# A change to a kernel

A Trainium2 kernel in Tile. Each change is traced through the code before it is run; then its result is given, and at the end why.

## The inputs

From the reference program:

~~~python
kernel_name = 'mk_recurrent_d2_jaxref_r8_9585d6'
~~~

The reference program's inputs, by name, type and shape:

~~~text
L0_attn_x: float32 [4, 512, 128]
L0_attn_Wq: float32 [128, 1024]
L0_attn_Wk: float32 [128, 1024]
L0_attn_Wv: float32 [128, 1024]
L0_attn_Wo: float32 [1024, 128]
L0_attn_betas: float32 [1, 16, 1, 64]
L0_attn_memory0: float32 [1, 16, 64, 64]
L0_attn_z0: float32 [1, 16, 1, 64]
L0_ffn_Wr: float32 [128, 8]
L0_ffn_Wg: float32 [8, 128, 64]
L0_ffn_Wu: float32 [8, 128, 64]
L0_ffn_Wd: float32 [8, 64, 128]
L0_ffn_Sg: float32 [128, 128]
L0_ffn_Su: float32 [128, 128]
L0_ffn_Sd: float32 [128, 128]
L0_ffn_expert_bias: float32 [8]
L1_attn_Wq: float32 [128, 128]
L1_attn_bq: float32 [128]
L1_attn_Wk: float32 [128, 128]
L1_attn_bk: float32 [128]
L1_attn_Wv: float32 [128, 128]
L1_attn_bv: float32 [128]
L1_attn_Wo: float32 [128, 128]
L1_attn_bo: float32 [128]
L1_attn_phase_modulators: float32 [16, 16]
L1_attn_interference_weights: float32 [16]
L1_ffn_wg1: float32 [128, 32]
L1_ffn_bg1: float32 [32]
L1_ffn_wg2: float32 [32, 8]
L1_ffn_w_in: float32 [8, 128, 256]
L1_ffn_w_out: float32 [8, 256, 128]
~~~

## The kernel

This version passes the check below. Parts that the changes do not touch are left out, as marked.

~~~python
import math
from contextlib import ExitStack
import numpy as np
import concourse.bass as bass
import concourse.tile as tile
from concourse import bass_isa, mybir
from concourse.masks import make_identity
from concourse._compat import with_exitstack
F32 = mybir.dt.float32
I32 = mybir.dt.int32
BF16 = mybir.dt.bfloat16
U32 = mybir.dt.uint32
# ... lines 13 to 15 left out
PSUM = bass.MemoryType.PSUM
P = 128
B, S, D = 4, 512, 128
NT = 16
EPS = 1e-5
H0, DK, LSEG = 16, 64, 64
NEG = -1e30
SUM_MIN, SUM_MAX = 1e-25, 1e30
CUT = 600.0
NE, F0 = 8, 64
HF, G1 = 256, 32
H1, D1, WL = 16, 8, 16
WC = 8
KERR = 2.7e-18 * 1000000.0
SCALE1 = 1.0 / math.sqrt(D1)
COS_IS_ONE = 2.0**-13
A = 0.325
# ... lines 33 to 40 left out
def channel_weights():
    s = LIMIT * np.cos((np.arange(161) + 0.5) * np.pi / 161)
    a = (1 - np.cos((np.arange(81) + 0.5) * np.pi / 81)) / 2
    parts = [np.exp(f * A * s) for f in (1, 2, 3)] + [s * s, s, np.ones_like(s)]
    c = np.linalg.lstsq(np.stack(parts, 1), np.exp(np.outer(s, a)), rcond=1e-15)[0]
    return np.polynomial.chebyshev.chebfit(2 * a - 1, c.T, POLY).T
def bc(ap, axis, n):
    shape = list(ap.shape)
    return ap.unsqueeze(axis).to_broadcast(shape[:axis] + [n] + shape[axis:])
class Kernel:
# ... lines 51 to 55 left out
    def load_first(self, pool, pool_attn):
# ... lines 57 to 60 left out
        self.wr = pool.tile([P, NE], F32, name="wr")
        nc.gpsimd.dma_start(out=self.wr, in_=i["L0_ffn_Wr"])
        self.ebias = pool.tile([P, NE], F32, name="ebias")
        nc.gpsimd.dma_start(out=self.ebias, in_=i["L0_ffn_expert_bias"].partition_broadcast(P))
        self.sg = pool.tile([P, 128], F32, name="sg")
        nc.gpsimd.dma_start(out=self.sg, in_=i["L0_ffn_Sg"])
        self.su = pool.tile([P, 128], F32, name="su")
        nc.gpsimd.dma_start(out=self.su, in_=i["L0_ffn_Su"])
        self.sd = pool.tile([P, D], F32, name="sd")
        nc.gpsimd.dma_start(out=self.sd, in_=i["L0_ffn_Sd"])
        self.wg = pool.tile([P, NE, F0], F32, name="wg")
        nc.sync.dma_start(out=self.wg, in_=i["L0_ffn_Wg"].rearrange("e d f -> d e f"))
        self.wu = pool.tile([P, NE, F0], F32, name="wu")
        nc.sync.dma_start(out=self.wu, in_=i["L0_ffn_Wu"].rearrange("e d f -> d e f"))
        self.wd = pool.tile([P, NE // 2, D], F32, name="wd")
# ... lines 76 to 89 left out
        be = i["L0_attn_betas"][0, :, 0].rearrange("(hp a p) v -> a p hp v", a=2, p=2)
# ... lines 91 to 97 left out
    def load_memory(self, pool):
# ... lines 99 to 106 left out
        for p in range(2):
            half = slice(p * 64, p * 64 + 64)
# ... lines 109 to 113 left out
        for a in range(2):
            half = self.cap[a * 64 : a * 64 + 64, a, :]
            nc.gpsimd.memset(half, CUT)
            nc.gpsimd.affine_select(
                out=half, in_=half, pattern=[[1, LSEG]], compare_op=ALU.is_ge, fill=NEG,
                base=0, channel_multiplier=-1,
            )
    def load_memory_any(self, pool):
# ... lines 122 to 125 left out
        for p in range(2):
            half = slice(p * 64, p * 64 + 64)
# ... lines 128 to 132 left out
        for p in range(2):
            half = self.mask[p * 64 : p * 64 + 64, :]
            nc.gpsimd.affine_select(
                out=half, in_=half, pattern=[[-1, LSEG]], compare_op=ALU.is_ge,
                fill=NEG, base=0, channel_multiplier=1,
            )
    def load_second_any(self, pool, keep):
        nc, i = self.nc, self.i
        for w in ("q", "k"):
# ... lines 142 to 149 left out
            for h in range(4):
                nc.gpsimd.dma_start(out=bt[h * 32 : h * 32 + D1, :], in_=bsrc[h])
            self.w1[w], self.b1[w] = t, bt
        self.wv = pool.tile([P, D], F32, name="l1wv")
        nc.sync.dma_start(out=self.wv, in_=i["L1_attn_Wv"])
        self.bv = pool.tile([P, D], F32, name="l1bv")
        nc.gpsimd.dma_start(out=self.bv, in_=i["L1_attn_bv"].partition_broadcast(P))
        self.w1["o"] = keep.tile([P, D], F32, name="l1wo")
        nc.sync.dma_start(out=self.w1["o"], in_=i["L1_attn_Wo"])
    def load_second(self, pool):
        nc, i = self.nc, self.i
        self.w1, self.b1, self.wt, self.bt = {}, {}, {}, {}
        for w in ("q", "k", "v"):
            self.w1[w] = pool.tile([P, D], F32, name=f"l1w{w}")
            nc.sync.dma_start(out=self.w1[w], in_=i[f"L1_attn_W{w}"])
            flat = pool.tile([P, D], F32, name=f"l1b{w}f")
            nc.gpsimd.dma_start(out=flat, in_=i[f"L1_attn_b{w}"].partition_broadcast(P))
            self.wt[w] = pool.tile([P, D], F32, name=f"l1w{w}t")
            self.bt[w] = pool.tile([P, D], F32, name=f"l1b{w}t")
            for to, src in ((self.wt[w], self.w1[w]), (self.bt[w], flat)):
                nc.gpsimd.tensor_copy(
                    to.rearrange("p (m r d) -> p m r d", m=4, r=4),
                    src.rearrange("p (r m d) -> p m r d", m=4, r=4),
                )
            if w != "v":
                self.b1[w] = pool.tile([P, 1], F32, name=f"l1b{w}")
                nc.gpsimd.dma_start(out=self.b1[w], in_=i[f"L1_attn_b{w}"].unsqueeze(1))
        self.b1["o"] = pool.tile([P, D], F32, name="l1bo")
        nc.gpsimd.dma_start(out=self.b1["o"], in_=i["L1_attn_bo"].partition_broadcast(P))
        self.pm = pool.tile([P, WL, H1], F32, name="pm")
        nc.gpsimd.dma_start(
            out=self.pm, in_=i["L1_attn_phase_modulators"].partition_broadcast(P)
        )
        self.iw = pool.tile([P, WL], F32, name="iw")
        nc.gpsimd.dma_start(
            out=self.iw, in_=i["L1_attn_interference_weights"].partition_broadcast(P)
        )
        self.pm_hw = pool.tile([P, 2], F32, name="pm_hw")
        self.iw_hw = pool.tile([P, 1], F32, name="iw_hw")
        phases = i["L1_attn_phase_modulators"].rearrange("w (q m o) -> o q w m", o=2, q=4)
        self.wo_rep = pool.tile([P, 4, D], F32, name="wo_rep")
        nc.gpsimd.memset(self.wo_rep, 0.0)
        wo = i["L1_attn_Wo"].rearrange("(q u d) f -> q d u f", u=4, q=4)
        for q in range(4):
            for o in range(2):
                rows = slice(o * 64 + q * WL, o * 64 + (q + 1) * WL)
                nc.gpsimd.dma_start(out=self.pm_hw[rows], in_=phases[o, q])
                nc.gpsimd.dma_start(
                    out=self.iw_hw[rows], in_=i["L1_attn_interference_weights"].unsqueeze(1)
                )
            for j in range(3):
                at = q * 32 + j * 9
                nc.sync.dma_start(out=self.wo_rep[at : at + D1], in_=wo[q])
    def load_experts(self, pool):
        nc, i = self.nc, self.i
        self.wg1 = pool.tile([P, G1], F32, name="wg1")
        nc.gpsimd.dma_start(out=self.wg1, in_=i["L1_ffn_wg1"])
        self.bg1 = pool.tile([G1, 1], F32, name="bg1")
        nc.gpsimd.dma_start(out=self.bg1, in_=i["L1_ffn_bg1"].unsqueeze(1))
        self.wg2 = pool.tile([G1, NE], F32, name="wg2")
        nc.gpsimd.dma_start(out=self.wg2, in_=i["L1_ffn_wg2"])
        self.w_in = pool.tile([P, NE, HF], F32, name="w_in")
        nc.sync.dma_start(out=self.w_in, in_=i["L1_ffn_w_in"].rearrange("e d h -> d e h"))
        self.w_out = pool.tile([P, NE, 2, D], F32, name="w_out")
        nc.sync.dma_start(
# ... lines 215 to 242 stand in the diff
        top = pool.tile([P, NT, 8], F32, name=f"top{layer}")
        idx = pool.tile([P, NT, 8], U32, name=f"idx{layer}")
        for n in range(NT):
            nc.vector.max(top[:, n, :], vals[:, n, :])
            nc.vector.max_index(idx[:, n, :], top[:, n, :], vals[:, n, :])
        idf = pool.tile([P, NT, 2], F32, name=f"idf{layer}")
        nc.vector.tensor_copy(idf, idx[:, :, 0:2])
        at = []
        for k in range(2):
            m = pool.tile([P, NT, NE], F32, name=f"at{layer}_{k}")
            nc.vector.tensor_tensor(
                m, bc(self.iota, 1, NT), bc(idf[:, :, k], 2, NE), ALU.is_equal
            )
            at.append(m)
        return top, at
    def pin(self, ins):
        return self.tc.keep_in_program_order(ins)
    def mm1(self, *args, **kw):
        return self.pin(self.nc.tensor.matmul(*args, **kw))
    def act1(self, *args, **kw):
# ... lines 263 to 335 stand in the diff
        self.sums0 = self.late.tile([P, 2, 2, 4], F32, name="sums0")
        nc.vector.memset(self.sums0, 1.0)
        with tc.tile_pool(name="a0", bufs=2) as pool, tc.tile_pool(
            name="a0p", bufs=1, space=PSUM
        ) as psum:
            nc.scalar.activation(self.gate, self.gate, AF.Sigmoid)
            gate2 = pool.tile([P, 4, 2, DK], F32, name="gate2", bufs=1)
            nc.vector.tensor_scalar(gate2, self.gate, -1.0, 1.0, ALU.mult, ALU.add)
            vone = []
            for k in range(3):
                t = pool.tile([P, 4, 2, DK + 1], F32, name=f"vone{k}", bufs=1)
                nc.gpsimd.memset(t[:, :, :, DK : DK + 1], 1.0)
                vone.append(t)
            qkv, attT, seg = {}, {}, {}
            def wide(name):
                return psum.tile([P, 2, S], F32, name=name, tag="w", bufs=3)
            def narrow(name):
                return psum.tile([P, S], F32, name=name, tag="t", bufs=2)
            def project(h):
                if h >= 2 * B:
                    return []
                qkv[h] = dst = [
                    pool.tile([P, 32, 64], F32, name=f"pj{h}_{wi}", tag=f"pj{wi}")
                    for wi in range(3)
                ]
                def chunk(wi, cq):
                    ps = narrow(f"pp{h}_{wi}_{cq}").rearrange("p (c k) -> p c k", c=4)
                    for c4 in range(4):
                        c = cq * 4 + c4
                        for p in range(2):
                            self.mm1(
                                ps[halves[p], c4, :],
                                lhsT=self.wqkv[wi][:, c * 64 : c * 64 + 64],
                                rhs=xnT[:, h * 2 + p, :], start=True, stop=True,
                            )
                    view = dst[wi].rearrange("d k (t c) -> d (k t) c", c=16)
                    self.act1(
                        view[:, :, cq * 4 : cq * 4 + 4], ps.rearrange("d c k -> d k c"), AF.Copy
# ... lines 374 to 380 left out
            def scores(n):
                q, k = blocks(n, 0), blocks(n, 1)
                ps = wide(f"sc{n}").rearrange("p x (hp c) -> p x hp c", hp=4)
                for hp in range(4):
                    for p in range(2):
                        two = slice(2 * hp, 2 * hp + 2)
                        self.mm1(
# ... lines 388 to 392 left out
                self.vec1(nc.vector.tensor_tensor(
                    e.rearrange("p x hp c -> p (x hp) c"),
                    ps.rearrange("p x hp c -> p (x hp) c"),
                    bc(self.cap.rearrange("p a j -> p (a j)"), 1, 8), ALU.min,
                ))
                self.act1(e, e, AF.Exp, scale=1.0 / math.sqrt(DK))
# ... lines 399 to 439 left out
            def memory(n):
                mz, sq = self.mz[(n % 8 + 1) % 2 + 1 if n % 8 else 0], seg[n][0]
                ps = wide(f"mm{n}")
                for hp in range(4):
                    for a in range(2):
                        at = hp % 2 * 130
# ... lines 446 to 454 left out
            def update(n):
# ... lines 456 to 465 left out
                for p in range(2):
                    half = halves[p]
# ... lines 468 to 472 left out
                for p in range(2):
                    half = halves[p]
# ... lines 475 to 479 left out
            def attend(n):
                e, v = seg[n]["e"], vone[n % 3]
                ps = wide(f"dot{n}")
                for hp in range(4):
                    for p in range(2):
                        at = (hp % 2 * 2 + p) * (DK + 1)
# ... lines 486 to 489 left out
                sums = pool.tile([P, 2, 4], F32, name=f"rd{n}", tag="rd")
# ... lines 491 to 510 left out
            def output(h):
# ... lines 512 to 520 left out
                sg = pool.tile([P, 2, D], F32, name=f"sg{h}", tag="sg")
# ... lines 522 to 569 left out
    def ffn1(self, xnT, between=()):
        nc, tc = self.nc, self.tc
        between = list(between)
        g1 = self.top.tile([P, NT, D], F32, name="g1", tag="g")
        with tc.tile_pool(name="f1", bufs=1) as pool, tc.tile_pool(
            name="f1p", bufs=1, space=PSUM
        ) as psum:
            lp = psum.tile([P, NT, NE], F32, name="lp1", tag="lp")
            for b in range(B):
                pg = psum.tile([P, 4, P], F32, name=f"pgr{b}", tag="ph", bufs=3)
# ... lines 580 to 598 left out
            top, at = self.top_two(pool, pb, 1)
# ... lines 600 to 602 left out
            nc.vector.tensor_add(gw, gw, at[1])
            acc = pool.tile([P, NT, D], F32, name="acc1")
            done = None
            for b in range(B):
                toks = xnT[:, b * 4 : b * 4 + 4, :]
                for e in range(NE):
# ... lines 609 to 611 left out
                    h = pool.tile([P, 2, 4, P], F32, name=f"h1_{b}_{e}", tag="h", bufs=3)
                    for c in range(2):
                        ph = psum.tile([P, 4, P], F32, name=f"ph{b}_{e}_{c}", tag="ph", bufs=3)
                        nc.tensor.matmul(
                            ph, lhsT=self.w_in[:, e, c * P : (c + 1) * P], rhs=toks,
# ... lines 617 to 619 left out
                    eo = psum.tile([P, 4, D], F32, name=f"eo1_{b}_{e}", tag="eo", bufs=3)
                    for k in range(4):
                        for c in range(2):
                            nc.tensor.matmul(
                                eo[:, k, :], lhsT=h[:, c, k, :], rhs=self.w_out[:, e, c, :],
                                start=(c == 0), stop=(c == 1),
                            )
                    for k in range(4):
                        n = b * 4 + k
                        if e == 0:
                            nc.vector.tensor_scalar_mul(
                                acc[:, n, :], eo[:, k, :], gw[:, n, e : e + 1]
                            )
                        else:
                            nc.vector.scalar_tensor_tensor(
                                acc[:, n, :], eo[:, k, :], gw[:, n, e : e + 1], acc[:, n, :],
                                ALU.mult, ALU.add,
                            )
            for b in range(B):
                nc.scalar.activation(
                    g1[:, b * 4 : b * 4 + 4, :], acc[:, b * 4 : b * 4 + 4, :], AF.Silu
                )
        return g1
    def cos_turns(self, out, turns, tmp):
        nc = self.nc
        nc.vector.tensor_scalar(tmp, turns, 0.25, MAGIC, ALU.add, ALU.add)
        nc.vector.scalar_tensor_tensor(tmp, tmp, MAGIC, turns, ALU.subtract, ALU.subtract)
        nc.scalar.activation(out, tmp, AF.Sin, bias=self.half_pi[: out.shape[0]], scale=-TWO_PI)
    def scales1(self, pool, keep):
        nc = self.nc
        nc.vector.tensor_scalar_mul(self.pm, self.pm, 1.0 / (2.0 * math.pi))
        tmp = pool.tile([P, WL, H1], F32, name="pmt")
        self.cos_turns(self.pm, self.pm, tmp)
        self.scl = keep.tile([P, H1, WL], F32, name="scl")
        nc.vector.scalar_tensor_tensor(
            self.scl.rearrange("p h w -> p w h"), self.pm, SCALE1, self.pm, ALU.mult, ALU.mult
        )
        nc.vector.tensor_scalar_mul(self.iw, self.iw, 1.0 / WL)
    def chebyshev(self, pool, a2, name):
        nc = self.nc
        rows, n = a2.shape
        t = pool.tile([rows, POLY + 1, n], F32, name=f"t{name}")
        nc.vector.memset(t[:, 0], 1.0)
        nc.vector.tensor_scalar_add(t[:, 1], a2, -1.0)
        for k in range(2, POLY + 1):
            nc.vector.scalar_tensor_tensor(
                t[:, k], t[:, 1], 2.0, t[:, k - 1], ALU.mult, ALU.mult
            )
            nc.vector.tensor_sub(t[:, k], t[:, k], t[:, k - 2])
        return t
    def mixing1(self, pool, keep):
        nc = self.nc
        w = channel_weights()
        self.to_den = keep.tile([P, 2, 4, 4, WL], F32, name="to_den")
        self.to_mix = keep.tile([P, 2, 2, 4, 32], F32, name="to_mix")
        nc.gpsimd.memset(self.to_mix, 0.0)
        self.diag = keep.tile([P, 4, 4], F32, name="diag")
        r = pool.tile([P, 1], F32, name="r")
        for q in range(4):
            nc.gpsimd.iota(
                r[q * 32 : q * 32 + 32], pattern=[[0, 1]], base=0, channel_multiplier=1,
                allow_small_or_imprecise_dtypes=True,
            )
        of = {}
        for each in (32, WL, D1):
            m = pool.tile([P, 4], F32, name=f"of{each}")
            nc.gpsimd.memset(m, 1.0)
            for at in range(0, P, each * 4):
                part = m[at : at + each * 4]
                nc.gpsimd.affine_select(
                    out=part, in_=part, pattern=[[-each, 4]], compare_op=ALU.is_ge, fill=0.0,
                    base=0, channel_multiplier=1,
                )
                nc.gpsimd.affine_select(
                    out=part, in_=part, pattern=[[each, 4]], compare_op=ALU.is_ge, fill=0.0,
                    base=each - 1, channel_multiplier=-1,
                )
            of[each] = m
        self.count = keep.tile([P, 4, 4], F32, name="count")
        nc.gpsimd.memset(self.count, 0.0)
        nc.gpsimd.memset(self.count[64:65, 2], 1.0)
        nc.vector.tensor_scalar_mul(self.count[0:32, 1], of[D1][0:32], SCALE1)
        nc.vector.tensor_scalar_mul(self.count[32:64, 0], of[D1][32:64], SCALE1**2)
        for at in range(0, P, 32):
            rows = slice(at, at + 32)
            nc.vector.tensor_scalar_mul(
                self.count[rows, 3], of[D1][rows], SCALE1**2 * (1.0 if at == 96 else 2.0)
            )
        cw = pool.tile([P, 6, POLY + 1], F32, name="cw")
        for j in range(6):
            for k in range(POLY + 1):
                nc.gpsimd.memset(cw[:, j, k : k + 1], float(w[j, k]))
        a2 = pool.tile([P, H1 * WL], F32, name="a2")
        nc.vector.tensor_scalar_mul(a2, self.scl.rearrange("p h w -> p (h w)"), 2.0 / SCALE1)
        t = self.chebyshev(pool, a2, "hw")
        for x in range(2):
            own = pool.tile([P, POLY + 1], F32, name=f"own{x}")
            for j in range(3):
                sel = pool.tile([P, 1], F32, name=f"sel{x}_{j}")
                nc.vector.tensor_scalar(sel, r, 9.0 * j + 8.0, None, ALU.is_equal)
                if j == 0:
                    nc.vector.tensor_scalar_mul(own, cw[:, 3 * x], sel)
                else:
                    nc.vector.scalar_tensor_tensor(
                        own, cw[:, 3 * x + j], sel, own, ALU.mult, ALU.add
                    )
            acc = pool.tile([P, H1 * WL], F32, name=f"acc_{x}")
            nc.vector.tensor_scalar_mul(acc, t[:, 0], own[:, 0:1])
            for k in range(1, POLY + 1):
                nc.vector.scalar_tensor_tensor(
                    acc, t[:, k], own[:, k : k + 1], acc, ALU.mult, ALU.add
                )
            nc.vector.tensor_tensor(
                self.to_den[:, x], acc.rearrange("p (q u w) -> p u q w", u=4, q=4),
                bc(bc(of[32], 1, 4), 3, WL), ALU.mult,
# ... lines 735 to 740 left out
        nc.vector.scalar_tensor_tensor(b2, turns, 2.0, turns, ALU.mult, ALU.mult)
        t = self.chebyshev(pool, b2, "u")
        c = pool.tile([P, 6, 2], F32, name="c6")
        part = pool.tile([P, 6, 2], F32, name="c6p")
        for k in range(POLY + 1):
            nc.vector.tensor_tensor(
                part if k else c, bc(cw[:, :, k], 2, 2), bc(t[:, k], 1, 6), ALU.mult
            )
            if k:
                nc.vector.tensor_add(c, c, part)
        nc.vector.tensor_scalar(c, c, self.iw_hw, 1.0 / WL, ALU.mult, ALU.mult)
        for x in range(2):
            for j in range(3):
                ch = pool.tile([P, 2, 4], F32, name=f"ch{x}_{j}")
                nc.vector.tensor_tensor(
                    ch, bc(c[:, 3 * x + j], 2, 4), bc(of[WL], 1, 2), ALU.mult
                )
                nc.vector.tensor_copy(
                    self.to_mix[:, x, :, :, 9 * j : 9 * j + D1], bc(ch, 3, D1)
                )
    def begin1(self):
        nc, keep = self.nc, self.keep1
        self.bounds = keep.tile([P, 2 * B * H1 + 2], F32, name="bounds")
        self.feat = keep.tile([P, 16, ROWS1 + P], F32, name="feat")
        nc.gpsimd.memset(self.feat[:, :, ROWS1 - 1 : ROWS1], 1.0)
        self.sets1 = []
        for k in range(2):
            strip = keep.tile([P, 4, H1, STRIP], F32, name=f"strip{k}")
            nc.gpsimd.memset(strip, 0.0)
            nc.gpsimd.memset(strip[:, :, :, 26:27], 1.0)
            lin = keep.tile([P, 2, 4, 4, 32], F32, name=f"lin{k}")
            nc.gpsimd.memset(lin, 0.0)
            self.sets1.append((strip, lin))
# ... lines 774 to 777 left out
    def prepare1(self, b, xnT):
        nc, pool, psum = self.nc, self.a1q, self.a1qp
        toks = xnT[:, b * 4 : b * 4 + 4, :]
        strip, lin = self.sets1[b % 2]
        norms = self.bounds[:, 0 : 2 * B * H1].rearrange("p (a b h) -> p a b h", a=2, b=B)
        now = self.now1[b] = {"strip": strip, "lin": lin}
        def tokens(w):
# ... lines 785 to 792 left out
            def rest(ps):
# ... lines 794 to 820 left out
                for d in range(1, 5):
                    at = ROWS1 + 32 * (d - 1)
# ... lines 823 to 838 left out
        def project(w):
# ... lines 840 to 843 left out
            def rest(ps):
# ... lines 845 to 852 left out
                dram = now["parts" + w] = self.a1d.tile(
                    [H1, 2, 4, D1, S], BF16, name=f"{w}d{b}", tag=f"{w}d"
                )
                for k in range(3):
                    part = pool.tile([P, S], BF16, name=f"part{w}{b}_{k}", tag=f"part{k}")
                    nc.gpsimd.tensor_copy(part, t)
                    if k < 2:
                        left = pool.tile([P, S], F32, name=f"left{w}{b}_{k}", tag="left", bufs=2)
# ... lines 861 to 893 left out
    def operands1(self, b, m):
        nc, now = self.nc, self.now1[b]
# ... lines 896 to 901 left out
    def features1(self, b, m):
# ... lines 903 to 909 left out
        for d in range(1, 5):
            rows = slice(d * 32 - 32, d * 32)
# ... lines 912 to 915 left out
        now, psum = self.now1[b], self.a1p
# ... lines 917 to 930 left out
        psum = self.a1p
# ... lines 932 to 948 left out
        psum = self.a1p
# ... lines 950 to 971 left out
        nc, psum = self.nc, self.a1p
# ... lines 973 to 992 left out
        with tc.tile_pool(name="a1", bufs=2) as self.a1, tc.tile_pool(
            name="a1p", bufs=1, space=PSUM
        ) as self.a1p:
# ... lines 996 to 1027 left out
                    self.acc = psum.tile([P, S], F32, name=f"acc{b}_{m}", tag="acc")
# ... lines 1029 to 1118 left out
        with tc.tile_pool(name="a0c", bufs=2) as pool, tc.tile_pool(
            name="a0cp", bufs=2, space=PSUM
        ) as psum:
# ... lines 1122 to 1148 left out
                        sg = pool.tile([P, D], F32, name=f"sg{n}", tag="sg")
# ... lines 1150 to 1182 left out
        sc = psum.tile([P, 8, 64], F32, name=f"sc{name}", tag="sd")
# ... lines 1184 to 1255 left out
        dot = psum.tile([P, 4, 2, DK], F32, name=f"dot{name}", tag="sd")
# ... lines 1257 to 1274 left out
    def project1_any(self, xnT, keep):
        nc, tc = self.nc, self.tc
        self.qk = {}
        with tc.tile_pool(name="p1", bufs=1) as pool, tc.tile_pool(
            name="p1p", bufs=1, space=PSUM
        ) as psum:
            for w in ("q", "k"):
                t = keep.tile([P, 4, NT, P], F32, name=f"l1{w}T")
                for u in range(4):
                    for b in range(B):
# ... lines 1285 to 1289 left out
                        nc.scalar.activation(
                            t[:, u, b * 4 : b * 4 + 4, :], ps, AF.Identity,
                            bias=self.b1[w][:, u : u + 1],
# ... lines 1293 to 1305 left out
    def attn1_any(self, g1):
        nc, tc = self.nc, self.tc
        tag = "c"
        with tc.tile_pool(name=f"a1{tag}", bufs=2) as pool, tc.tile_pool(
# ... lines 1310 to 1328 left out
    def head1(self, pool, psum, name, n, b, h, comb):
        nc = self.nc
        u, rows = h // 4, slice((h % 4) * 32, (h % 4) * 32 + D1)
        ps = psum.tile([P, S], F32, name=f"s{name}", tag="s")
        nc.tensor.matmul(
            ps, lhsT=self.qk["q"][rows, u, n, :],
            rhs=self.qk["k"][rows, u, b * 4 : b * 4 + 4, :], start=True, stop=True,
        )
        acc = pool.tile([P, S], F32, name=f"acc{name}", tag="acc")
        for w0 in range(0, WL, WC):
            part = f"{name}_{w0}"
            ex = pool.tile([P, WC, S], F32, name=f"ex{part}", tag="ex", bufs=3)
            den = pool.tile([P, WC], F32, name=f"den{part}", tag="den")
            scl = self.scl[:, h, w0 : w0 + WC]
            nc.vector.tensor_tensor(ex, bc(ps, 1, WC), bc(scl, 2, S), ALU.mult)
            tu = pool.tile([P, WC, S], F32, name=f"tu{part}", tag="tu", bufs=1)
            tm = pool.tile([P, WC, S], F32, name=f"tm{part}", tag="tm", bufs=1)
            nc.scalar.activation(
                tu, ex, AF.Square, scale=math.sqrt(KERR / (2.0 * math.pi))
            )
            self.cos_turns(tu, tu, tm)
            nc.vector.tensor_mul(ex, ex, tu)
            nmx = pool.tile([P, WC], F32, name=f"nmx{part}", tag="nmxc")
            nc.vector.tensor_reduce(nmx, ex, AX.X, ALU.max, negate=True)
            for w in range(WC):
                nc.scalar.activation(
                    ex[:, w, :], ex[:, w, :], AF.Exp, bias=nmx[:, w : w + 1],
                    accum_out=den[:, w : w + 1],
                )
            nc.vector.reciprocal(den, den)
            nc.vector.tensor_mul(den, den, self.iw[:, w0 : w0 + WC])
            for w in range(WC):
                if w0 + w == 0:
                    nc.vector.tensor_scalar_mul(acc, ex[:, w, :], den[:, w : w + 1])
                else:
                    nc.vector.scalar_tensor_tensor(
                        acc, ex[:, w, :], den[:, w : w + 1], acc, ALU.mult, ALU.add
                    )
        pt = psum.tile([P, 4, P], F32, name=f"pt{name}", tag="pt")
        for k in range(4):
            nc.tensor.transpose(pt[:, k, :], acc[:, k * P : (k + 1) * P], self.ident)
        aT = pool.tile([P, 4, P], F32, name=f"aT{name}", tag="aT")
        nc.scalar.copy(aT, pt)
        pav = psum.tile([P, D1], F32, name=f"pav{name}", tag="o")
        for k in range(4):
            nc.tensor.matmul(
                pav, lhsT=aT[:, k, :],
                rhs=self.v[:, b * 4 + k, h * D1 : (h + 1) * D1],
                start=(k == 0), stop=(k == 3),
            )
        nc.vector.tensor_copy(comb[:, h * D1 : (h + 1) * D1], pav)
    def run(self):
        nc, tc, ctx = self.nc, self.tc, self.ctx
        self.top = ctx.enter_context(tc.tile_pool(name="top", bufs=1))
        self.eps = self.top.tile([P, 1], F32, name="eps")
        nc.vector.memset(self.eps, EPS)
        self.half_pi = self.top.tile([P, 1], F32, name="half_pi")
        nc.vector.memset(self.half_pi, math.pi / 2.0)
        self.ident = self.top.tile([P, P], F32, name="ident")
        make_identity(nc, self.ident)
        self.iota = self.top.tile([P, NE], F32, name="iota")
        nc.gpsimd.iota(
            self.iota, pattern=[[1, NE]], base=0, channel_multiplier=0,
            allow_small_or_imprecise_dtypes=True,
        )
        self.x = self.top.tile([P, NT, D], F32, name="x")
        late = self.late = ctx.enter_context(tc.tile_pool(name="late", bufs=1))
        with tc.tile_pool(name="wf1", bufs=1) as wf1:
# ... lines 1397 to 1413 stand in the diff
            ) as psum:
                xnT = self.layernorm(pool, psum, 1)
            second = ExitStack()
            keep, prep, prepp, dram = (
                tc.tile_pool(name="a1k", bufs=1, side="right"),
                tc.tile_pool(name="a1q", bufs=1, side="right"),
                tc.tile_pool(name="a1qp", bufs=1, space=PSUM, side="right"),
                tc.tile_pool(name="a1d", bufs=2, space=bass.MemoryType.DRAM),
            )
            self.keep1, self.a1q, self.a1qp, self.a1d = map(
                second.enter_context, (keep, prep, prepp, dram)
            )
            self.begin1()
            first = [
# ... lines 1428 to 1433 stand in the diff
        over = nc.values_load(flag[0:1, 0:1], min_val=0, max_val=1)
        with tc.If(over > 0):
            self.run_any()
    def run_any(self):
        tc = self.tc
        with tc.tile_pool(name="wf1c", bufs=1) as wf1:
            self.load_experts(wf1)
# ... lines 1441 to 1451 stand in the diff
            ) as psum:
                xnT = self.layernorm(pool, psum, 3)
            g1 = self.ffn1(xnT)
        with tc.tile_pool(name="keep", bufs=1) as keep:
            with tc.tile_pool(name="l2c", bufs=1) as pool:
                self.load_second_any(pool, keep)
                self.project1_any(xnT, keep)
            self.attn1_any(g1)
@with_exitstack
def kernel_body(ctx: ExitStack, tc: tile.TileContext, ins: dict, out: bass.AP):
    Kernel(ctx, tc, ins, out).run()
_OUTS = [((4, 512, 128), "float32")]
def kernel(**inputs):
    import numpy as _np
    import concourse.bacc as _bacc
    from concourse.bass_utils import run_bass_kernel_spmd as _run
    nc = _bacc.Bacc("TRN2", target_bir_lowering=False, num_devices=1)
    arrays, args = {}, {}
    for name in inputs:
        a = _np.ascontiguousarray(inputs[name])
        arrays[f"in_{name}_dram"] = a
        args[name] = nc.dram_tensor(
# ... lines 1474 to 1479 left out
    with tile.TileContext(nc) as tc:
        kernel_body(tc, args, out)
    r = _run(nc, [arrays], core_ids=[0])
    return r.results[0]["out_0_dram"]
~~~

## The check

Each version is built for the chip and then run in the instruction-level simulator with its race detector on. The run must end, and the outputs must be finite and agree with the reference within bounds. A version can fail by a data race, a semaphore race, a deadlock, NaN or inf, wrong values, a read of memory that it has not written, or a refusal by the build. The simulator fills memory that was never written with NaN and refuses most reads of bytes that still belong to an earlier tile. Tile gives a tile its slot at its first write; tiles of one tag take their slots in the order in which the code first writes them, while other ready work may be reordered; a deadlock over slots is found when the kernel is built.

## Change 1, to the kernel above

~~~diff
--- before.py
+++ after.py
@@ -215,28 +215,35 @@
             out=self.w_out,
             in_=i["L1_ffn_w_out"].rearrange("e (c p) d -> p e c d", p=P),
         )
+    def norm_sums(self, pool, mv, layer, tiles):
+        nc = self.nc
+        for n in tiles:
+            st = pool.tile([P, 6], F32, name=f"st{layer}_{n}", tag="st", bufs=3)
+            self.vec1(nc.vector.bn_stats(st, self.x[:, n, :]))
+            self.vec1(nc.vector.bn_aggr(mv[:, n, :], st))
+    def norm_scale(self, mv, rstd, tiles):
+        self.act1(rstd[:, tiles], mv[:, tiles, 1], AF.Sqrt, bias=self.eps)
+        self.vec1(self.nc.vector.reciprocal(rstd[:, tiles], rstd[:, tiles]))
+    def normed(self, pool, mv, rstd, layer, n):
+        xn = pool.tile([P, D], F32, name=f"xn{layer}_{n}", tag="xn", bufs=4)
+        self.vec1(self.nc.vector.tensor_scalar(
+            xn, self.x[:, n, :], mv[:, n, 0:1], rstd[:, n : n + 1], ALU.subtract, ALU.mult
+        ))
+        return xn
     def layernorm(self, pool, psum, layer):
         nc = self.nc
         mv = pool.tile([P, NT, 2], F32, name=f"mv{layer}")
-        for n in range(NT):
-            st = pool.tile([P, 6], F32, name=f"st{layer}_{n}", tag="st", bufs=3)
-            nc.vector.bn_stats(st, self.x[:, n, :])
-            nc.vector.bn_aggr(mv[:, n, :], st)
         rstd = pool.tile([P, NT], F32, name=f"rstd{layer}")
-        nc.scalar.activation(rstd, mv[:, :, 1], AF.Sqrt, bias=self.eps)
-        nc.vector.reciprocal(rstd, rstd)
+        self.norm_sums(pool, mv, layer, range(NT))
+        self.norm_scale(mv, rstd, slice(0, NT))
         xnT = self.top.tile([P, NT, P], F32, name=f"xnT{layer}", tag="xnT")
         for b in range(B):
             pt = psum.tile([P, 4, P], F32, name=f"lnt{layer}_{b}", tag="t", bufs=2)
             for k in range(4):
-                n = b * 4 + k
-                xn = pool.tile([P, D], F32, name=f"xn{layer}_{n}", tag="xn", bufs=4)
-                nc.vector.tensor_scalar(
-                    xn, self.x[:, n, :], mv[:, n, 0:1], rstd[:, n : n + 1],
-                    ALU.subtract, ALU.mult,
-                )
-                nc.tensor.transpose(pt[:, k, :], xn, self.ident)
-            nc.scalar.copy(xnT[:, b * 4 : b * 4 + 4, :], pt)
+                self.pin(nc.tensor.transpose(
+                    pt[:, k, :], self.normed(pool, mv, rstd, layer, b * 4 + k), self.ident
+                ))
+            self.act1(xnT[:, b * 4 : b * 4 + 4, :], pt, AF.Copy)
         return xnT
     def top_two(self, pool, vals, layer):
         nc = self.nc
@@ -263,73 +270,181 @@
         return self.pin(self.nc.scalar.activation(*args, **kw))
     def vec1(self, ins):
         return self.pin(ins)
-    def ffn0(self, xnT):
+    def begin0(self, pool):
+        nc = self.nc
+        pick = pool.tile([96, NE // 2, 2, F0], F32, name="pick0")
+        nc.gpsimd.memset(pick, 1.0)
+        for at in range(0, 96, 32):
+            for sign in (1, -1):
+                part = pick[at : at + 32]
+                nc.gpsimd.affine_select(
+                    out=part, in_=part, pattern=[[-2 * sign, NE // 2], [-sign, 2], [0, F0]],
+                    compare_op=ALU.is_ge, fill=0.0, base=0, channel_multiplier=sign,
+                )
+        self.pick0 = pool.tile([96, NE // 2, 2, F0], BF16, name="pick0b")
+        nc.gpsimd.tensor_copy(self.pick0, pick)
+        self.parts0 = []
+        for k in range(2):
+            t = pool.tile([P, 4, 96], F32, name=f"parts{k}")
+            nc.gpsimd.memset(t, 0.0)
+            self.parts0.append(t)
+    def norm_ffn0(self, layer):
         nc, tc = self.nc, self.tc
-        g0 = self.top.tile([P, NT, D], F32, name="g0", tag="g")
-        with tc.tile_pool(name="f0", bufs=1) as pool, tc.tile_pool(
-            name="f0p", bufs=1, space=PSUM
+        v = nc.vector
+        xnT = self.top.tile([P, NT, P], F32, name=f"xnT{layer}", tag="xnT")
+        g0 = self.top.tile([P, NT, D], F32, name=f"g0_{layer}", tag="g")
+        with tc.tile_pool(name=f"f0_{layer}", bufs=1) as pool, tc.tile_pool(
+            name=f"f0p_{layer}", bufs=1, space=PSUM
         ) as psum:
-            lp = psum.tile([P, NT, NE], F32, name="lp0", tag="sh")
-            for n in range(NT):
-                nc.tensor.matmul(
-                    lp[:, n, :], lhsT=xnT[:, n, :], rhs=self.wr, start=True, stop=True
-                )
-            lg = pool.tile([P, NT, NE], F32, name="lg0")
-            nc.vector.tensor_tensor(lg, lp, bc(self.ebias, 1, NT), ALU.add)
-            top, at = self.top_two(pool, lg, 0)
-            ex = pool.tile([P, NT], F32, name="ex")
-            nc.vector.tensor_tensor(ex, top[:, :, 1], top[:, :, 0], ALU.subtract)
-            nc.scalar.activation(ex, ex, AF.Exp)
-            p1 = pool.tile([P, NT], F32, name="p1")
-            nc.vector.tensor_scalar_add(p1, ex, 1.0)
-            nc.vector.reciprocal(p1, p1)
-            p2 = pool.tile([P, NT], F32, name="p2")
-            nc.vector.tensor_mul(p2, ex, p1)
-            rw = pool.tile([P, NT, NE], F32, name="rw")
-            nc.vector.tensor_mul(rw, at[0], bc(p1, 2, NE))
-            nc.vector.tensor_mul(at[1], at[1], bc(p2, 2, NE))
-            nc.vector.tensor_add(rw, rw, at[1])
+            self.begin0(pool)
+            mv = pool.tile([P, NT, 2], F32, name=f"mv{layer}")
+            rstd = pool.tile([P, NT], F32, name=f"rstd{layer}")
+            top = pool.tile([P, NT, 8], F32, name=f"top{layer}")
+            idx = pool.tile([P, NT, 8], U32, name=f"idx{layer}")
+            now, xn, lg, rw, part, hs, eo = {}, {}, {}, {}, {}, {}, {}
+            def tiles(b):
+                return slice(b * 4, b * 4 + 4)
+            def name(what, *at):
+                return "_".join(map(str, (what, layer) + at))
+            def sums(b):
+                self.norm_sums(pool, mv, layer, range(b * 4, b * 4 + 4))
+            def normed(b):
+                xn[b] = [self.normed(pool, mv, rstd, layer, b * 4 + k) for k in range(4)]
+            def turned(b):
+                pt = psum.tile([P, 4, P], F32, name=name("lnt", b), tag="t")
+                for k in range(4):
+                    self.pin(nc.tensor.transpose(pt[:, k, :], xn[b][k], self.ident))
+                self.act1(xnT[:, tiles(b), :], pt, AF.Copy)
+            def logits(b):
+                ps = psum.tile([P, 4, NE], F32, name=name("lp", b), tag="pw")
+                for k in range(4):
+                    self.mm1(
+                        ps[:, k, :], lhsT=xnT[:, b * 4 + k, :], rhs=self.wr, start=True, stop=True
+                    )
+                lg[b] = ps
+            def glu(w_gate, w_up, b, j):
+                toks = xnT[:, tiles(b), :]
+                pg = psum.tile([P, 4, P], F32, name=name("pg", b, j), tag="pg", bufs=2)
+                pu = psum.tile([P, 4, P], F32, name=name("pu", b, j), tag="pu", bufs=2)
+                self.mm1(pg, lhsT=w_gate, rhs=toks, start=True, stop=True)
+                self.mm1(pu, lhsT=w_up, rhs=toks, start=True, stop=True)
+                return pg, pu
+            def shared(b):
+                hs[b] = glu(self.sg, self.su, b, "s")
+            def shared_h(b):
+                pg, pu = hs[b]
+                h = pool.tile([P, 4, P], F32, name=name("hs", b), tag="hs", bufs=2)
+                self.act1(h, pg, AF.Silu)
+                self.vec1(v.tensor_mul(h, h, pu))
+                hs[b] = h
+            def chosen(b):
+                t = pool.tile([P, 4, NE], F32, name=name("lg", b), tag="lg", bufs=2)
+                self.vec1(v.tensor_tensor(t, lg[b], bc(self.ebias, 1, 4), ALU.add))
+                for k in range(4):
+                    n = b * 4 + k
+                    self.vec1(v.max(top[:, n, :], t[:, k, :]))
+                    self.vec1(v.max_index(idx[:, n, :], top[:, n, :], t[:, k, :]))
+                th = pool.tile([P, 4], F32, name=name("th", b), tag="th", bufs=2)
+                self.vec1(v.tensor_tensor(
+                    th, top[:, tiles(b), 1], top[:, tiles(b), 0], ALU.subtract
+                ))
+                self.act1(th, th, AF.Tanh, scale=0.5)
+                idf = pool.tile([P, 4, 2], F32, name=name("idf", b), tag="idf", bufs=2)
+                self.vec1(v.tensor_copy(idf, idx[:, tiles(b), 0:2]))
+                at = []
+                for k in range(2):
+                    m = pool.tile([P, 4, NE], F32, name=name("at", b, k), tag=f"at{k}", bufs=2)
+                    self.vec1(v.tensor_tensor(
+                        m, bc(self.iota, 1, 4), bc(idf[:, :, k], 2, NE), ALU.is_equal
+                    ))
+                    at.append(m)
+                rw[b] = th, at
+            def weights(b):
+                th, at = rw[b]
+                for k in range(2):
+                    w = pool.tile([P, 4], F32, name=name("w", b, k), tag=f"w{k}", bufs=2)
+                    self.vec1(v.tensor_scalar(w, th, k - 0.5, 0.5, ALU.mult, ALU.add))
+                    self.vec1(v.tensor_mul(at[k], at[k], bc(w, 2, NE)))
+                left, parts = at[0], self.parts0[b % 2]
+                self.vec1(v.tensor_add(left, at[0], at[1]))
+                for k in range(3):
+                    place = parts[:, :, k * 32 : k * 32 + NE]
+                    r = pool.tile([P, 4, NE], BF16, name=name("r", b, k), tag="r", bufs=2)
+                    self.vec1(v.tensor_copy(r, left))
+                    self.vec1(v.tensor_copy(place, r))
+                    if k < 2:
+                        self.vec1(v.tensor_sub(left, left, place))
+            def spread(b):
+                pt = psum.tile([P, 4, P], F32, name=name("rwt", b), tag="t")
+                for k in range(4):
+                    self.pin(nc.tensor.transpose(pt[:96, k, :], self.parts0[b % 2][:, k], self.ident))
+                part[b] = pool.tile([96, 4, P], BF16, name=name("part", b), tag="part", bufs=2)
+                self.act1(part[b], pt[:96], AF.Copy)
+            def down(b, j, h, w):
+                if j < 0:
+                    eo[b] = psum.tile([P, 4, D], F32, name=name("eo", b), tag="eo", bufs=2)
+                for k in range(4):
+                    self.mm1(
+                        eo[b][:, k, :], lhsT=h[:, k, :], rhs=w,
+                        start=(j < 0 and k == 0), stop=(j == NE // 2 - 1 and k == 3),
+                    )
+                if j == NE // 2 - 1:
+                    self.act1(g0[:, tiles(b), :], eo[b], AF.Silu)
+            first = {(b, 0): [(spread, b)] for b in range(1, B)}
+            then = {
+                (0, 0): [(turned, 1)],
+                (0, 1): [(logits, 1), (shared, 1), (sums, 2)],
+                (0, 2): [(shared_h, 1), (chosen, 1)],
+                (0, 3): [(weights, 1), (sums, 3)],
+                (1, 0): [(self.norm_scale, mv, rstd, slice(8, 16)), (normed, 2)],
+                (1, 1): [(turned, 2), (normed, 3)],
+                (1, 2): [(logits, 2), (shared, 2), (chosen, 2)],
+                (1, 3): [(shared_h, 2), (weights, 2), (turned, 3)],
+                (2, 0): [(logits, 3), (shared, 3)],
+                (2, 1): [(shared_h, 3), (chosen, 3)],
+                (2, 2): [(weights, 3)],
+            }
+            def do(list_):
+                for f, *args in list_:
+                    f(*args)
+            for b in range(2):
+                sums(b)
+                self.norm_scale(mv, rstd, tiles(b))
+                normed(b)
+                if b == 0:
+                    turned(0)
+                    logits(0)
+                    shared(0)
+            shared_h(0)
+            chosen(0)
+            weights(0)
+            spread(0)
+            late = None
             for b in range(B):
-                toks = xnT[:, b * 4 : b * 4 + 4, :]
-                def glu(w_gate, w_up, name):
-                    pg = psum.tile([P, 4, P], F32, name=f"pg{name}", tag="pg", bufs=2)
-                    pu = psum.tile([P, 4, P], F32, name=f"pu{name}", tag="pu", bufs=2)
-                    nc.tensor.matmul(pg, lhsT=w_gate, rhs=toks, start=True, stop=True)
-                    nc.tensor.matmul(pu, lhsT=w_up, rhs=toks, start=True, stop=True)
-                    h = pool.tile([P, 4, P], F32, name=f"h{name}", tag="h", bufs=3)
-                    nc.scalar.activation(h, pg, AF.Silu)
-                    nc.vector.tensor_mul(h, h, pu)
-                    return h
-                acc = pool.tile([P, 4, D], F32, name=f"acc0_{b}", tag="acc", bufs=2)
-                h = glu(self.sg, self.su, f"s{b}")
-                sh = psum.tile([P, 4, D], F32, name=f"sh{b}", tag="sh")
-                for k in range(4):
-                    nc.tensor.matmul(
-                        sh[:, k, :], lhsT=h[:, k, :], rhs=self.sd, start=True, stop=True
-                    )
-                nc.scalar.copy(acc, sh)
                 for j in range(NE // 2):
-                    h = glu(
-                        self.wg[:, 2 * j : 2 * j + 2, :].rearrange("d e f -> d (e f)"),
-                        self.wu[:, 2 * j : 2 * j + 2, :].rearrange("d e f -> d (e f)"),
-                        f"{b}_{j}",
-                    )
-                    for r in range(2):
-                        e, half = 2 * j + r, slice(r * 64, r * 64 + 64)
-                        eo = psum.tile([P, 4, D], F32, name=f"eo{b}_{e}", tag=f"eo{r}")
-                        for k in range(4):
-                            nc.tensor.matmul(
-                                eo[:, k, :], lhsT=h[half, k, :], rhs=self.wd[half, j, :],
-                                start=True, stop=True,
-                            )
-                        for k in range(4):
-                            n = b * 4 + k
-                            nc.vector.scalar_tensor_tensor(
-                                acc[:, k, :], eo[:, k, :], rw[:, n, e : e + 1], acc[:, k, :],
-                                ALU.mult, ALU.add,
-                            )
-                nc.scalar.activation(g0[:, b * 4 : b * 4 + 4, :], acc, AF.Silu)
-        return g0
+                    pair = slice(2 * j, 2 * j + 2)
+                    pg, pu = glu(
+                        self.wg[:, pair, :].rearrange("d e f -> d (e f)"),
+                        self.wu[:, pair, :].rearrange("d e f -> d (e f)"), b, j,
+                    )
+                    h = pool.tile([P, 4, P], F32, name=name("h", b, j), tag="h", bufs=3)
+                    self.act1(h, pg, AF.Silu)
+                    do(first.get((b, j), []))
+                    if late:
+                        down(*late)
+                    if j == 0:
+                        down(b, -1, hs[b], self.sd)
+                    pw = psum.tile([P, 4, P], F32, name=name("pw", b, j), tag="pw")
+                    self.mm1(
+                        pw, lhsT=self.pick0[:, j].rearrange("e r f -> e (r f)"), rhs=part[b],
+                        start=True, stop=True,
+                    )
+                    self.vec1(v.tensor_mul(h, h, pu))
+                    self.vec1(v.tensor_mul(h, h, pw))
+                    late = b, j, h, self.wd[:, j, :]
+                    do(then.get((b, j), []))
+            down(*late)
+        return xnT, g0
     def attn0(self, xnT, g0):
         nc, tc = self.nc, self.tc
         halves = [slice(0, 64), slice(64, 128)]
@@ -1397,17 +1512,10 @@
             with tc.tile_pool(name="w0", bufs=1) as w0:
                 with tc.tile_pool(name="wf0", bufs=1) as wf0:
                     self.load_first(wf0, w0)
+                    xnT, g0 = self.norm_ffn0(0)
                     self.load_memory(w0)
-                    self.load_second(late)
-                    self.load_experts(wf1)
-                    with tc.tile_pool(name="ln0", bufs=1) as pool, tc.tile_pool(
-                        name="ln0p", bufs=1, space=PSUM
-                    ) as psum:
-                        xnT = self.layernorm(pool, psum, 0)
-                    with tc.tile_pool(name="mx", bufs=1) as mx:
-                        self.scales1(mx, late)
-                        self.mixing1(mx, late)
-                        g0 = self.ffn0(xnT)
+                self.load_second(late)
+                self.load_experts(wf1)
                 self.attn0(xnT, g0)
             with tc.tile_pool(name="ln1", bufs=1) as pool, tc.tile_pool(
                 name="ln1p", bufs=1, space=PSUM
@@ -1428,6 +1536,9 @@
                 (lambda pe=pe, rest=rest: (lambda ps: lambda: rest(ps))(pe()))
                 for pe, rest in self.prepare1(0, xnT).values()
             ]
+            with tc.tile_pool(name="mx", bufs=1) as mx:
+                self.scales1(mx, late)
+                self.mixing1(mx, late)
             g1 = self.ffn1(xnT, first)
         flag = self.attn1(xnT, g1)
         second.close()
@@ -1441,11 +1552,7 @@
             with tc.tile_pool(name="w0c", bufs=1) as w0:
                 self.load_first(w0, w0)
                 self.load_memory_any(w0)
-                with tc.tile_pool(name="ln2", bufs=1) as pool, tc.tile_pool(
-                    name="ln2p", bufs=1, space=PSUM
-                ) as psum:
-                    xnT = self.layernorm(pool, psum, 2)
-                g0 = self.ffn0(xnT)
+                xnT, g0 = self.norm_ffn0(2)
                 self.attn0_any(xnT, g0)
             with tc.tile_pool(name="ln3", bufs=1) as pool, tc.tile_pool(
                 name="ln3p", bufs=1, space=PSUM
~~~

### Trace

1. The diff in order.
- `layernorm` is split into `norm_sums`, `norm_scale` and `normed`; instructions become pinned; tags `st`, `xn`, `t` are unchanged.
- `begin0` adds `pick0` ([96, 4, 2, 64], bf16) and two zeroed `parts` tiles ([P, 4, 96]).
- `norm_ffn0` replaces `ffn0`: PSUM tags `t` (1), `pw` (1), `pg` (2), `pu` (2), `eo` (2); SBUF tags `lg`, `th`, `idf`, `at*`, `w*`, `r`, `part`, `hs` (2 each) and `h` (3); a schedule in the dicts `first` and `then`.
- `run` moves `load_second`, `load_experts`, `scales1` and `mixing1` later; `run_any` calls `norm_ffn0(2)`.

2. Layernorm helpers. `norm_sums` writes `mv[:, n, :]` for its tiles, `norm_scale` reads `mv[:, tiles, 1]` and writes `rstd[:, tiles]`. For b = 0 and 1 the prologue runs sums, scale, normed in that order. For 2 and 3: `(sums, 2)` at (0,1), `(sums, 3)` at (0,3), `norm_scale` on slice(8, 16) at (1,0), `normed` 2 at (1,0) and 3 at (1,1). Every read follows its write. The `xn` tag has 4 slots: `normed(1)` is written after the code of `turned(0)`, `normed(2)` after `turned(1)` at (0,0), `normed(3)` after `turned(2)` at (1,1). Those slots are free in code order.

3. `begin0`. The two selects keep p - 2j - r >= 0 and its negative, so a 1 survives only where p = 2j + r within each block of 32. Blocks start at 0, 32, 64. For j = 3, r = 1 the row is 7. Rows 8 to 31 of a block become zero in `pick0`, and `parts` columns 8 to 31 of a block stay zero from the memset. All bytes of both operands are written.

4. Weights. Is the tanh form right? th = tanh((l2 - l1)/2); k = 0 gives 0.5 - 0.5 th = sigmoid(l1 - l2), k = 1 gives 0.5 + 0.5 th. That is the old p1 and p2. `left` is split into three bf16 pieces by copy and subtract, and the bf16 matmul against 0/1 rows sums them in fp32. K = 96 on both operands, M = 128, N = 512, one bank. The `tensor_mul` with `pu` or `pw` takes one PSUM input each, as the Trainium skill's PSUM page requires of VectorE.

5. The `eo` accumulation. `start=(j < 0 and k == 0)` clears the bits of the whole bank on the first matmul; k = 1..3 of j = -1 then meet clear bits and overwrite, and j = 0..3 add. The PSUM page states exactly this rule for `first_mm`. The matmuls are pinned, so the clear comes first. `wd[:, j, :]` contracts both experts' 64 rows, which matches `h` rows (e f). This closes.

6. Bank count. [P, 4, P] fp32 is 2048 bytes, one bank. 1 + 1 + 2 + 2 + 2 = 8 banks, the whole PSUM, so no tag has a spare.

7. Tag `t`, one slot. Code order: `turned(0)`, `spread(0)`, `turned(1)` at (0,0), `spread(1)` at (1,0), and so on. Each is followed directly by its ACT Copy, so each is released before the next needs it.

8. Tags `pg` and `pu`, two slots. `shared(1)` at the end of (0,1) takes one of each; `glu` of (0,2) takes the other, which (0,1) released through its Silu and its `h * pu`. `shared_h(1)` reads the shared pair at the end of (0,2), before the glu of (0,3). The slots come round.

9. Tag `pw`, one slot, used by two kinds of tile: `name("lp", b)` with `tag="pw"` in `logits`, and `name("pw", b, j)` with `tag="pw"` in the loop. First writes in code order: lp 0, pw 0_0, pw 0_1, lp 1, pw 0_2, pw 0_3, ... lp 0 is read by `chosen(0)` in the prologue, before pw 0_0. pw 0_0 and pw 0_1 are each read by `v.tensor_mul(h, h, pw)` in their own trip. So far the slot is free each time.

10. Does lp 1 give up the slot in time? `(0, 1): [(logits, 1), (shared, 1), (sums, 2)]` writes it at the end of trip (0,1). Its only reader is the first instruction of `chosen(1)`: `self.vec1(v.tensor_tensor(t, lg[b], bc(self.ebias, 1, 4), ALU.add))`. That is called from `(0, 2): [(shared_h, 1), (chosen, 1)]`, and `do(then.get((b, j), []))` stands at the end of the trip. Before that in trip (0,2) come `pw = psum.tile(..., tag="pw")`, its `self.mm1(...)`, and `self.vec1(v.tensor_mul(h, h, pw))`.

11. The dependencies of trip (0,2): the matmul into pw 0_2 needs the only `pw` slot, held by lp 1 until the add in `chosen(1)` has read it. `tensor_mul(h, h, pw)` needs that matmul. The add in `chosen(1)` is on VectorE too, and both go through `vec1`, which calls `keep_in_program_order`; the add therefore stays behind the multiply. Matmul waits for add, add waits for multiply, multiply waits for matmul: a closed cycle.

12. Can reordering open it? Tiles of one tag are first written in code order, so pw 0_2 cannot pass lp 1, and lp 1 is already in. With the code and its pins as they stand, the add cannot go earlier. Nothing copies lp 1 out elsewhere: `lg[b] = ps` only keeps a reference.

13. Other blocks. For b = 2, `(1, 2): [(logits, 2), (shared, 2), (chosen, 2)]` writes and reads within one list, which is fine. For b = 3, logits at (2,0) and chosen at (2,1) repeat the cycle around pw 2_1. `run_any` uses the same method.

14. The moves in `run`. `scales1` reads `self.pm` and `self.iw`, loaded by `load_second(late)`, still earlier in code; `mixing1` reads `self.scl` after `scales1`. Both still precede `attn1`. Whether any of the `prepare1` work in `first` reads `scl` lies in lines left out, but those callables run only inside `ffn1`, after `mixing1`.

15. Weighing. Arithmetic, operands, accumulation bits and the bank total hold. The cycle on the single `pw` slot at trip (0,2) is met on every schedule that keeps the pins, and it precedes any run because slot deadlocks show at the build. The forecast is a deadlock.

Verdict before the run: it deadlocks (chance of passing: 4 in 100).

### Result

The version deadlocked.

~~~text
DeadlockException: Deadlock detected!
Tile pw_0_0_2_326 (needed by I-327, InstMatmult from kernel.py::268) is waiting for a slot of tag 'pw' of pool 'f0p_0' (bufs=1); all of that tag's slots are held by lp_0_1_295.
If the tiles on a line above must be live at the same time, raise bufs= for their tag or give some of them another tag.
  line 1587, in kernel: with tile.TileContext(nc) as tc:
~~~

## Trying a fix

Steps 10 and 11 found this: pw_0_0_2 is the tile of trip (0,2) in layer 0, and lp_0_1, holding the one slot of tag 'pw' in pool 'f0p_0', is the logits tile of b = 1. Step 13's repeat for b = 3 is mended too.

~~~diff
--- before.py
+++ after.py
@@ -394,6 +394,6 @@
             then = {
                 (0, 0): [(turned, 1)],
-                (0, 1): [(logits, 1), (shared, 1), (sums, 2)],
-                (0, 2): [(shared_h, 1), (chosen, 1)],
+                (0, 1): [(logits, 1), (shared, 1), (chosen, 1), (sums, 2)],
+                (0, 2): [(shared_h, 1)],
                 (0, 3): [(weights, 1), (sums, 3)],
                 (1, 0): [(self.norm_scale, mv, rstd, slice(8, 16)), (normed, 2)],
@@ -401,6 +401,6 @@
                 (1, 2): [(logits, 2), (shared, 2), (chosen, 2)],
                 (1, 3): [(shared_h, 2), (weights, 2), (turned, 3)],
-                (2, 0): [(logits, 3), (shared, 3)],
-                (2, 1): [(shared_h, 3), (chosen, 3)],
+                (2, 0): [(logits, 3), (shared, 3), (chosen, 3)],
+                (2, 1): [(shared_h, 3)],
                 (2, 2): [(weights, 3)],
             }
~~~

Each `logits` is now read by `chosen` in the same list, as b = 2 already does, so the `pw` slot is free before the next trip. The eight banks stay; `lg`, `th`, `idf` and `at*` have two slots, and their earlier users have finished. `weights` still follows `chosen`. The `pg` and `pu` turns are unchanged. What remains is a fault the deadlock hid, such as a value error in the unprinted parts. Chance of passing: 85 in 100.

The patched version passed the check.

The pass confirms that both cycles on `pw` are gone and that the moved calls fit slots and space, though the patched version was not run on a chip. The patch cures the fault. It gives up the one-trip gap between `logits` and `chosen` for b = 1 and 3. The forecast's "Each `logits` is now read by `chosen` in the same list" is false for b = 0: the prologue calls both directly. No run tested the b = 3 hunk alone.

## Why change 1 failed

The deciding rule comes from the code and from the stated behaviour of Tile: tiles of one tag are first written in code order, and pinned instructions keep theirs. With one slot, a tile's last reader must therefore be able to go before the next tile's first write. Here the pins held the reader, the add on `lp` 1, behind the multiply, which needs the next tile, `pw` 0_2.

Before the change, `ffn0` wrote all logits into one tile `lp0` of tag `sh`, and the add into `lg` read it before the first `sh` tile of the loop was written.

On a chip. The build stops while the instructions are being ordered, so no program exists and nothing reaches a chip.

The trace in hindsight. The forecast of a deadlock was right, and for the right cause. Steps 9 to 12 decided it. Recounted: 1 + 1 + 2 + 2 + 2 = 8 banks, and `pw` has one slot.

Step 13's second cycle, lp 3 against pw 2_1, follows from the same lines, but the failing build did not report it. Step 14 rested partly on left-out lines of `prepare1`; the first result could not settle them, because the build stopped, while the pass of the patched version shows no fault from the moves in `run`.

To carry over. When tiles share a tag, list their first writes in code order and find, for each tile, the later tile that needs its slot: the next one where the tag has one slot. Check that no reader of the earlier tile is held, by its data or by a pinned order, behind an instruction that needs the later tile. Placing the last reader before the later tile's first write in the code is a simple way to avoid such a cycle; a reader that stands after it is safe only if it can still be scheduled before it.
